# First-layer FFN moved to float32r matmuls with split high/low activations, processed in two token halves

A Trainium2 kernel in Tile, reviewed for correctness before it was run.

## The reference

~~~python
import numpy as np
import jax
import jax.numpy as jnp
def _softmax(x, axis=-1):
    return jax.nn.softmax(x, axis=axis)
def _gelu(x):
    return jax.nn.gelu(x, approximate=True)
def _silu(x):
    return jax.nn.silu(x)
def _sigmoid(x):
    return jax.nn.sigmoid(x)
def _layernorm(x, axis=-1, eps=1e-05):
    m = jnp.mean(x, axis=axis, keepdims=True)
    v = jnp.var(x, axis=axis, keepdims=True)
    return (x - m) / jnp.sqrt(v + eps)
def _scatter_add(tgt, idx, src, axis=0):
    return tgt.at[idx].add(src)
def _segment_sum(src, seg, n):
    return jax.ops.segment_sum(src, seg, n)
kernel_name = 'mk_prb_d2_jaxref_r8_9703f1'
def setup_inputs(seed: int=0):
    np.random.seed(seed)
    _w = jnp.asarray
    def _L0_attn_setup():
        import jax, jax.numpy as jnp
        import numpy as np
        D_MODEL = 512
        NUM_HEADS = 32
        HEAD_DIM = D_MODEL // NUM_HEADS
        Q_LAT = 12
        KV_LAT = 4
        B, S = (2, 256)
        key = jax.random.key(seed)
        ks = jax.random.split(key, 6)
        sc = lambda fan_in: 1.0 / np.sqrt(fan_in)
        return {'x': jax.random.normal(ks[0], (B, S, D_MODEL), jnp.float32), 'Wq_d': jax.random.normal(ks[1], (D_MODEL, Q_LAT), jnp.float32) * sc(D_MODEL), 'bq_d': jnp.zeros((Q_LAT,), jnp.float32), 'W_qk': jax.random.normal(ks[2], (Q_LAT, NUM_HEADS * KV_LAT), jnp.float32) * sc(Q_LAT), 'b_qk': jnp.zeros((NUM_HEADS * KV_LAT,), jnp.float32), 'Wkv_d': jax.random.normal(ks[3], (D_MODEL, KV_LAT), jnp.float32) * sc(D_MODEL), 'bkv_d': jnp.zeros((KV_LAT,), jnp.float32), 'Wv_u': jax.random.normal(ks[4], (KV_LAT, NUM_HEADS * HEAD_DIM), jnp.float32) * sc(KV_LAT), 'bv_u': jnp.zeros((NUM_HEADS * HEAD_DIM,), jnp.float32), 'Wo': jax.random.normal(ks[5], (NUM_HEADS * HEAD_DIM, D_MODEL), jnp.float32) * sc(NUM_HEADS * HEAD_DIM), 'bo': jnp.zeros((D_MODEL,), jnp.float32)}
    _L0_attn_in = _L0_attn_setup()
    def _L0_ffn_setup():
        import jax, jax.numpy as jnp
        import numpy as np
        HD, M = (512, 1792)
        key = jax.random.key(seed)
        k_x, k_g, k_u, k_d = jax.random.split(key, 4)
        scale = 1.0 / np.sqrt(HD)
        x = jax.random.normal(k_x, (4, 256, HD), dtype=jnp.float16)
        W_gate = jax.random.normal(k_g, (M, HD), dtype=jnp.float16) * jnp.float16(scale)
        W_up = jax.random.normal(k_u, (M, HD), dtype=jnp.float16) * jnp.float16(scale)
        W_down = jax.random.normal(k_d, (HD, M), dtype=jnp.float16) * jnp.float16(1.0 / np.sqrt(M))
        return {'x': x, 'W_gate': W_gate, 'W_up': W_up, 'W_down': W_down}
    _L0_ffn_in = _L0_ffn_setup()
    def _L1_attn_setup():
        import jax, jax.numpy as jnp
        import numpy as np
        from jax import lax
        H = 512
        DIN = 1024
        N = 16
        K = 4
        R = 32
        B_SZ = 2
        L = 256
        EPS = 1e-06
        def rmsnorm(x, w):
            return x * lax.rsqrt(jnp.mean(x * x, axis=-1, keepdims=True) + EPS) * w
        def _selective_scan(x, dt, A, Bm, Cm):
            xT = jnp.transpose(x, (2, 0, 1))
            dtT = jnp.transpose(dt, (2, 0, 1))
            BT = jnp.transpose(Bm, (2, 0, 1))
            CT = jnp.transpose(Cm, (2, 0, 1))
            def step(h, inp):
                x_t, dt_t, B_t, C_t = inp
                dA = jnp.exp(dt_t[..., None] * A)
                dBx = dt_t[..., None] * B_t[:, None, :] * x_t[..., None]
                h = dA * h + dBx
                y = jnp.einsum('bdn,bn->bd', h, C_t)
                return (h, y)
            h0 = jnp.zeros((x.shape[0], x.shape[1], A.shape[1]), dtype=x.dtype)
            _, ys = lax.scan(step, h0, (xT, dtT, BT, CT))
            return jnp.transpose(ys, (1, 2, 0))
        key = jax.random.key(seed)
        ks = jax.random.split(key, 8)
        hidden_states = jax.random.normal(ks[0], (B_SZ, L, H), dtype=jnp.float32)
        s = 0.02
        in_proj_w = jax.random.normal(ks[1], (H, 2 * DIN), dtype=jnp.float32) * s
        conv_w = jax.random.normal(ks[2], (DIN, K), dtype=jnp.float32) * 0.2
        conv_b = jax.random.normal(ks[3], (DIN,), dtype=jnp.float32) * 0.02
        x_proj_w = jax.random.normal(ks[4], (R + 2 * N, DIN), dtype=jnp.float32) * s
        dt_proj_w = jax.random.normal(ks[5], (DIN, R), dtype=jnp.float32) * s
        dt_bias = jax.random.normal(ks[6], (DIN,), dtype=jnp.float32) * 0.5 - 4.0
        A_log = jnp.log(jnp.broadcast_to(jnp.arange(1, N + 1, dtype=jnp.float32)[None, :], (DIN, N)))
        D_param = jnp.ones((DIN,), dtype=jnp.float32)
        out_proj_w = jax.random.normal(ks[7], (H, DIN), dtype=jnp.float32) * s
        dt_ln_w = jnp.ones((R,), dtype=jnp.float32)
        B_ln_w = jnp.ones((N,), dtype=jnp.float32)
        C_ln_w = jnp.ones((N,), dtype=jnp.float32)
        return dict(hidden_states=hidden_states, in_proj_w=in_proj_w, conv_w=conv_w, conv_b=conv_b, x_proj_w=x_proj_w, dt_proj_w=dt_proj_w, dt_bias=dt_bias, A_log=A_log, D_param=D_param, out_proj_w=out_proj_w, dt_ln_w=dt_ln_w, B_ln_w=B_ln_w, C_ln_w=C_ln_w)
    _L1_attn_in = _L1_attn_setup()
    def _L1_ffn_setup():
        import jax, jax.numpy as jnp
        import numpy as np
        R = 16
        ALPHA = 32
        SCALING = ALPHA / R
        E = 8
        TOP_K = 2
        key = jax.random.key(seed)
        ks = jax.random.split(key, 5)
        B, S, D = (4, 256, 512)
        x = jax.random.normal(ks[0], (B, S, D), dtype=jnp.float32)
        base_W = jax.random.normal(ks[1], (D, D), dtype=jnp.float32) * 0.02
        router_W = jax.random.normal(ks[2], (E, D), dtype=jnp.float32) * 0.02
        lora_A = jax.random.normal(ks[3], (E, D, R), dtype=jnp.float32) * 0.02
        lora_B = jax.random.normal(ks[4], (E, R, D), dtype=jnp.float32) * 0.02
        return {'x': x, 'base_W': base_W, 'router_W': router_W, 'lora_A': lora_A, 'lora_B': lora_B}
    _L1_ffn_in = _L1_ffn_setup()
    _d = {'L0_attn_x': _L0_attn_in['x'], 'L0_attn_Wq_d': _L0_attn_in['Wq_d'], 'L0_attn_bq_d': _L0_attn_in['bq_d'], 'L0_attn_W_qk': _L0_attn_in['W_qk'], 'L0_attn_b_qk': _L0_attn_in['b_qk'], 'L0_attn_Wkv_d': _L0_attn_in['Wkv_d'], 'L0_attn_bkv_d': _L0_attn_in['bkv_d'], 'L0_attn_Wv_u': _L0_attn_in['Wv_u'], 'L0_attn_bv_u': _L0_attn_in['bv_u'], 'L0_attn_Wo': _L0_attn_in['Wo'], 'L0_attn_bo': _L0_attn_in['bo'], 'L0_ffn_W_gate': _L0_ffn_in['W_gate'], 'L0_ffn_W_up': _L0_ffn_in['W_up'], 'L0_ffn_W_down': _L0_ffn_in['W_down'], 'L1_attn_in_proj_w': _L1_attn_in['in_proj_w'], 'L1_attn_conv_w': _L1_attn_in['conv_w'], 'L1_attn_conv_b': _L1_attn_in['conv_b'], 'L1_attn_x_proj_w': _L1_attn_in['x_proj_w'], 'L1_attn_dt_proj_w': _L1_attn_in['dt_proj_w'], 'L1_attn_dt_bias': _L1_attn_in['dt_bias'], 'L1_attn_A_log': _L1_attn_in['A_log'], 'L1_attn_D_param': _L1_attn_in['D_param'], 'L1_attn_out_proj_w': _L1_attn_in['out_proj_w'], 'L1_attn_dt_ln_w': _L1_attn_in['dt_ln_w'], 'L1_attn_B_ln_w': _L1_attn_in['B_ln_w'], 'L1_attn_C_ln_w': _L1_attn_in['C_ln_w'], 'L1_ffn_base_W': _L1_ffn_in['base_W'], 'L1_ffn_router_W': _L1_ffn_in['router_W'], 'L1_ffn_lora_A': _L1_ffn_in['lora_A'], 'L1_ffn_lora_B': _L1_ffn_in['lora_B']}
    _x0 = _d['L0_attn_x']
    _d['L0_attn_x'] = jax.random.normal(jax.random.fold_in(jax.random.key(seed), 1), (4, 256, 512), dtype=_x0.dtype)
    del _x0
    return _d
def reference(L0_attn_x, L0_attn_Wq_d, L0_attn_bq_d, L0_attn_W_qk, L0_attn_b_qk, L0_attn_Wkv_d, L0_attn_bkv_d, L0_attn_Wv_u, L0_attn_bv_u, L0_attn_Wo, L0_attn_bo, L0_ffn_W_gate, L0_ffn_W_up, L0_ffn_W_down, L1_attn_in_proj_w, L1_attn_conv_w, L1_attn_conv_b, L1_attn_x_proj_w, L1_attn_dt_proj_w, L1_attn_dt_bias, L1_attn_A_log, L1_attn_D_param, L1_attn_out_proj_w, L1_attn_dt_ln_w, L1_attn_B_ln_w, L1_attn_C_ln_w, L1_ffn_base_W, L1_ffn_router_W, L1_ffn_lora_A, L1_ffn_lora_B):
    def _L0_attn_ref(x, Wq_d, bq_d, W_qk, b_qk, Wkv_d, bkv_d, Wv_u, bv_u, Wo, bo):
        import jax, jax.numpy as jnp
        import numpy as np
        D_MODEL = 512
        NUM_HEADS = 32
        HEAD_DIM = D_MODEL // NUM_HEADS
        Q_LAT = 12
        KV_LAT = 4
        B, S = (2, 256)
        b, s, _ = x.shape
        C_q = x @ Wq_d + bq_d
        C_kv = x @ Wkv_d + bkv_d
        q = (C_q @ W_qk + b_qk).reshape(b, s, NUM_HEADS, KV_LAT)
        scores = jnp.einsum('bqhd,bkd->bhqk', q, C_kv) / jnp.sqrt(jnp.asarray(KV_LAT, x.dtype))
        attn = jax.nn.softmax(scores, axis=-1)
        V = (C_kv @ Wv_u + bv_u).reshape(b, s, NUM_HEADS, HEAD_DIM)
        out = jnp.einsum('bhqk,bkhd->bqhd', attn, V).reshape(b, s, NUM_HEADS * HEAD_DIM)
        return out @ Wo + bo
    def _L0_ffn_ref(x, W_gate, W_up, W_down):
        import jax, jax.numpy as jnp
        import numpy as np
        HD, M = (512, 1792)
        gate = jnp.einsum('bsh,mh->bsm', x, W_gate)
        up = jnp.einsum('bsh,mh->bsm', x, W_up)
        h = jax.nn.silu(gate) * up
        out = jnp.einsum('bsm,hm->bsh', h, W_down)
        return out
    def _L1_attn_ref(hidden_states, in_proj_w, conv_w, conv_b, x_proj_w, dt_proj_w, dt_bias, A_log, D_param, out_proj_w, dt_ln_w, B_ln_w, C_ln_w):
        import jax, jax.numpy as jnp
        import numpy as np
        from jax import lax
        H = 512
        DIN = 1024
        N = 16
        K = 4
        R = 32
        B_SZ = 2
        L = 256
        EPS = 1e-06
        def rmsnorm(x, w):
            return x * lax.rsqrt(jnp.mean(x * x, axis=-1, keepdims=True) + EPS) * w
        def _selective_scan(x, dt, A, Bm, Cm):
            xT = jnp.transpose(x, (2, 0, 1))
            dtT = jnp.transpose(dt, (2, 0, 1))
            BT = jnp.transpose(Bm, (2, 0, 1))
            CT = jnp.transpose(Cm, (2, 0, 1))
            def step(h, inp):
                x_t, dt_t, B_t, C_t = inp
                dA = jnp.exp(dt_t[..., None] * A)
                dBx = dt_t[..., None] * B_t[:, None, :] * x_t[..., None]
                h = dA * h + dBx
                y = jnp.einsum('bdn,bn->bd', h, C_t)
                return (h, y)
            h0 = jnp.zeros((x.shape[0], x.shape[1], A.shape[1]), dtype=x.dtype)
            _, ys = lax.scan(step, h0, (xT, dtT, BT, CT))
            return jnp.transpose(ys, (1, 2, 0))
        proj = hidden_states @ in_proj_w
        x, z = jnp.split(proj, 2, axis=-1)
        x = jnp.transpose(x, (0, 2, 1))
        z = jnp.transpose(z, (0, 2, 1))
        Lq = x.shape[-1]
        xp = jnp.pad(x, ((0, 0), (0, 0), (K - 1, 0)))
        xc = conv_b[None, :, None]
        for k in range(K):
            xc = xc + conv_w[None, :, k:k + 1] * xp[:, :, k:k + Lq]
        xc = jax.nn.silu(xc)
        ssm_p = jnp.einsum('bdl,ed->ble', xc, x_proj_w)
        dt_r = rmsnorm(ssm_p[..., :R], dt_ln_w)
        Bm = rmsnorm(ssm_p[..., R:R + N], B_ln_w)
        Cm = rmsnorm(ssm_p[..., R + N:], C_ln_w)
        dt = jnp.einsum('blr,dr->bdl', dt_r, dt_proj_w)
        dt = jax.nn.softplus(dt + dt_bias[None, :, None])
        A = -jnp.exp(A_log)
        Bm = jnp.transpose(Bm, (0, 2, 1))
        Cm = jnp.transpose(Cm, (0, 2, 1))
        ys = _selective_scan(xc, dt, A, Bm, Cm)
        y = (ys + D_param[None, :, None] * xc) * jax.nn.silu(z)
        return jnp.einsum('bdl,hd->blh', y, out_proj_w)
    def _L1_ffn_ref(x, base_W, router_W, lora_A, lora_B):
        import jax, jax.numpy as jnp
        import numpy as np
        R = 16
        ALPHA = 32
        SCALING = ALPHA / R
        E = 8
        TOP_K = 2
        base = jnp.einsum('bsd,od->bso', x, base_W)
        logits = jnp.einsum('bsd,ed->bse', x, router_W)
        probs = jax.nn.softmax(logits.astype(jnp.float32), axis=-1)
        top_vals, top_idx = jax.lax.top_k(probs, TOP_K)
        rw = top_vals / jnp.sum(top_vals, axis=-1, keepdims=True)
        w_dense = jnp.sum(jax.nn.one_hot(top_idx, E, dtype=rw.dtype) * rw[..., None], axis=-2).astype(x.dtype)
        mid = jnp.einsum('bsd,edr->bser', x, lora_A)
        mid = mid * w_dense[..., None]
        inc = jnp.einsum('bser,erd->bsd', mid, lora_B)
        return base + inc * SCALING
    x = L0_attn_x
    xn = _layernorm(x, axis=-1)
    x = x + _L0_attn_ref(xn, L0_attn_Wq_d, L0_attn_bq_d, L0_attn_W_qk, L0_attn_b_qk, L0_attn_Wkv_d, L0_attn_bkv_d, L0_attn_Wv_u, L0_attn_bv_u, L0_attn_Wo, L0_attn_bo) + _L0_ffn_ref(xn, L0_ffn_W_gate, L0_ffn_W_up, L0_ffn_W_down)
    xn = _layernorm(x, axis=-1)
    x = x + _L1_attn_ref(xn, L1_attn_in_proj_w, L1_attn_conv_w, L1_attn_conv_b, L1_attn_x_proj_w, L1_attn_dt_proj_w, L1_attn_dt_bias, L1_attn_A_log, L1_attn_D_param, L1_attn_out_proj_w, L1_attn_dt_ln_w, L1_attn_B_ln_w, L1_attn_C_ln_w) + _L1_ffn_ref(xn, L1_ffn_base_W, L1_ffn_router_W, L1_ffn_lora_A, L1_ffn_lora_B)
    return x
~~~

## The kernel before

This version passed the check below.

~~~python
from contextlib import ExitStack
import concourse.bass as bass
import concourse.tile as tile
from concourse import mybir
from concourse._compat import with_exitstack
F16 = mybir.dt.float16
F32 = mybir.dt.float32
AF = mybir.ActivationFunctionType
ALU = mybir.AluOpType
AX = mybir.AxisListType
PSUM = bass.MemoryType.PSUM
DRAM = bass.MemoryType.DRAM
P = 128
B, S, D = 4, 256, 512
T = B * S
NTB = T // P
HC = D // P
NH, KVL, QL = 32, 4, 12
M = 1792
MC = M // P
DIN, NST, KC, RK = 1024, 16, 4, 32
DC = DIN // P
NE, LR = 8, 16
NG = 4
LN_EPS = 1e-5
RMS_EPS = 1e-6
C_ID, C_REP, C_MK, C_MQ, C_REV, C_BLK, C_END = 0, 128, 256, 260, 264, 280, 344
V_CW, V_CB, V_DB, V_AL, V_D, V_END = 0, 4, 5, 6, 22, 23
@with_exitstack
def block_kernel(
    ctx: ExitStack,
    tc: tile.TileContext,
    x_d: bass.AP,
    cst_d: bass.AP,
    wlat_d: bass.AP,
    wqk_d: bass.AP,
    blat_d: bass.AP,
    wvt_d: bass.AP,
    wo_d: bass.AP,
    bo_d: bass.AP,
    wgu_d: bass.AP,
    wd_d: bass.AP,
    inx_d: bass.AP,
    inz_d: bass.AP,
    vec_d: bass.AP,
    xp_d: bass.AP,
    dtw_d: bass.AP,
    lnw_d: bass.AP,
    ow_d: bass.AP,
    base_d: bass.AP,
    rl_d: bass.AP,
    lb_d: bass.AP,
    out_d: bass.AP,
):
    nc = tc.nc
    mm = nc.tensor.matmul
    keep = ctx.enter_context(tc.tile_pool(name="keep", bufs=1))
    x = keep.tile([P, NTB, D], F32, name="x")
    for tb in range(NTB):
        (nc.sync if tb % 2 == 0 else nc.scalar).dma_start(
            x[:, tb, :], x_d[tb * P : (tb + 1) * P, :]
        )
    cst = keep.tile([P, C_END], F32, name="cst")
    nc.sync.dma_start(cst, cst_d)
    ident = cst[:, C_ID : C_ID + P]
    rep = cst[:, C_REP : C_REP + P]
    eps = keep.tile([P, 2], F32, name="eps")
    nc.vector.memset(eps[:, 0:1], LN_EPS)
    nc.vector.memset(eps[:, 1:2], RMS_EPS)
    def layernorm_T(tbs, pool, psum, dst, bufs):
        n = len(tbs)
        mv = pool.tile([P, n, 2], F32, tag="ln_mv", name="mv", bufs=2)
        for i, tb in enumerate(tbs):
            st = pool.tile([P, 6], F32, tag="ln_st", name="st", bufs=2)
            nc.vector.bn_stats(st, x[:, tb, :])
            nc.vector.bn_aggr(mv[:, i, :], st)
        rs = pool.tile([P, n], F32, tag="ln_rs", name="rs", bufs=2)
        nc.scalar.activation(rs, mv[:, :, 1], AF.Sqrt, bias=eps[:, 0:1])
        nc.vector.reciprocal(rs, rs)
        for i, tb in enumerate(tbs):
            xn = pool.tile([P, D], F32, tag="ln_xn", name="xn", bufs=bufs)
            nc.vector.tensor_scalar(
                xn, x[:, tb, :], mv[:, i, 0:1], rs[:, i : i + 1], ALU.subtract, ALU.mult
            )
            pt = psum.tile([P, HC, P], F32, tag="mm", name="pt")
            for hc in range(HC):
                nc.tensor.transpose(pt[:, hc, :], xn[:, hc * P : (hc + 1) * P], ident)
            out = dst[:, :, i * P : (i + 1) * P]
            if i % 2 == 0:
                nc.vector.tensor_copy(out, pt)
            else:
                nc.scalar.copy(out, pt)
    l0 = ctx.enter_context(ExitStack())
    ps0 = ExitStack()
    psmm = ps0.enter_context(tc.tile_pool(name="psmm", bufs=3, space=PSUM))
    pssc = ps0.enter_context(tc.tile_pool(name="pssc", bufs=2, space=PSUM))
    psav = ps0.enter_context(tc.tile_pool(name="psav", bufs=1, space=PSUM))
    att = ExitStack()
    ap1 = att.enter_context(tc.tile_pool(name="att", bufs=1, side="right"))
    wlat = ap1.tile([P, HC, QL + P], F32, name="wlat")
    nc.sync.dma_start(wlat, wlat_d)
    wqk = ap1.tile([QL, 1 + 2 * P], F32, name="wqk")
    nc.sync.dma_start(wqk, wqk_d)
    blat = ap1.tile([P, 3], F32, name="blat")
    nc.sync.dma_start(blat, blat_d)
    mat = l0.enter_context(tc.tile_pool(name="mat", bufs=1))
    m_att = mat.tile([P, 2, D], F32, name="m_att")
    with tc.tile_pool(name="fold", bufs=1) as fold:
        wvt = fold.tile([P, 4, P], F32, name="wvt")
        nc.scalar.dma_start(wvt, wvt_d)
        wo = fold.tile([P, 4, D], F32, name="wo")
        nc.scalar.dma_start(wo, wo_d)
        bo = fold.tile([1, D + P], F32, name="bo")
        nc.sync.dma_start(bo, bo_d)
        for hf in range(2):
            pm = psmm.tile([P, D], F32, tag="mm", name="pm")
            for c in range(2):
                mm(pm, lhsT=wvt[:, 2 * hf + c, :], rhs=wo[:, 2 * hf + c, :],
                   start=(c == 0), stop=(c == 1 and hf == 1))
            if hf == 0:
                mm(pm, lhsT=bo[:, D : D + P], rhs=bo[:, 0:D], start=False, stop=True)
            nc.vector.tensor_copy(m_att[:, hf, :], pm)
    ffn = l0.enter_context(tc.tile_pool(name="ffn", bufs=1))
    hT = ffn.tile([P, MC, T], F32, name="hT")
    wd = ffn.tile([P, MC, D], F32, name="wd")
    o8n = ffn.tile([P, 2, T], F32, name="o8n")
    xnT = ap1.tile([P, HC, T], F32, name="xnT")
    kT = ap1.tile([P, T], F32, name="kT")
    q8 = ap1.tile([P, 2, T], F32, name="q8")
    zk = ap1.tile([P, NTB, 56], F32, name="zk")
    nc.gpsimd.memset(zk, 0.0)
    mpl2 = []
    for i in range(2):
        t = ap1.tile([P, 2, 2, 4, 4, 8], F32, name=f"mpl{i}")
        nc.gpsimd.memset(t, 0.0)
        mpl2.append(t)
    for th in range(2):
        tok = slice(th * 512, (th + 1) * 512)
        layernorm_T(range(4 * th, 4 * th + 4), ap1, psmm, xnT[:, :, tok], 2)
        pc = psmm.tile([P, 512], F32, tag="mm", name="pc")
        for hc in range(HC):
            mm(pc[:QL, :], lhsT=wlat[:, hc, 0:QL], rhs=xnT[:, hc, tok],
               start=(hc == 0), stop=(hc == HC - 1))
        cq = ap1.tile([QL, 512], F32, tag="cq", name="cq", bufs=2)
        nc.scalar.activation(cq, pc[:QL, :], AF.Identity, bias=wqk[:, 0:1])
        pk = psmm.tile([P, 512], F32, tag="mm", name="pk")
        for hc in range(HC):
            mm(pk, lhsT=wlat[:, hc, QL:], rhs=xnT[:, hc, tok],
               start=(hc == 0), stop=(hc == HC - 1))
        nc.scalar.activation(kT[:, tok], pk, AF.Identity, bias=blat[:, 2:3])
        for hf in range(2):
            pq = psmm.tile([P, 512], F32, tag="mm", name="pq")
            mm(pq, lhsT=wqk[:, 1 + hf * P : 1 + (hf + 1) * P], rhs=cq, start=True, stop=True)
            nc.vector.tensor_scalar(
                q8[:, hf, tok], pq, blat[:, hf : hf + 1], 1.0 / KVL**0.5, ALU.add, ALU.mult
            )
        pz = psmm.tile([P, 4, 8], F32, tag="mm", name="pz")
        for i in range(4):
            nc.tensor.transpose(
                pz[:, i, :], kT[0:8, th * 512 + i * P : th * 512 + (i + 1) * P], ident[0:8, 0:8]
            )
        nc.vector.tensor_copy(zk[:, 4 * th : 4 * th + 4, 24:32], pz)
    def scores_max(b):
        kbd = ap1.tile([P, 4, S], F32, tag="kbd", name="kbd")
        for h4 in range(4):
            nc.vector.tensor_scalar_mul(
                kbd[:, h4, :], kT[:, b * S : (b + 1) * S], cst[:, C_MK + h4 : C_MK + h4 + 1]
            )
        mpl = mpl2[b % 2]
        for qb in range(2):
            q0 = b * S + qb * P
            for hf in range(2):
                for gp in range(2):
                    for hp in range(2):
                        sc = pssc.tile([P, 2, 512], F32, tag="sc", name="sc")
                        for j in range(2):
                            r0 = 32 * (2 * gp + j)
                            mm(sc[:, j, :], lhsT=q8[r0 : r0 + 32, hf, q0 : q0 + P],
                               rhs=kbd[r0 : r0 + 32, 2 * hp : 2 * hp + 2, :],
                               start=True, stop=True)
                        nc.vector.tensor_reduce(
                            mpl[:, qb, hf, 2 * gp : 2 * gp + 2, 2 * hp : 2 * hp + 2, 4],
                            sc.rearrange("p j (h k) -> p j h k", h=2), AX.X, ALU.max,
                        )
        return mpl
    def attend(b, mpl):
        pm = psmm.tile([P, 2, S], F32, tag="mm", name="pmT")
        for hf in range(2):
            for qb in range(2):
                nc.tensor.transpose(
                    pm[:, hf, qb * P : (qb + 1) * P],
                    mpl[:, qb, hf].rearrange("p g h r -> p (g h r)"), ident,
                )
        qm = ap1.tile([P, 2, S], F32, tag="qm", name="qm", bufs=1)
        nc.vector.tensor_tensor(qm, pm, q8[:, :, b * S : (b + 1) * S], ALU.add)
        qbd = []
        for hf in range(2):
            t = ap1.tile([P, 4, S], F32, tag="qbd", name="qbd", bufs=2)
            for h4 in range(4):
                nc.vector.tensor_scalar_mul(
                    t[:, h4, :], qm[:, hf, :], cst[:, C_MQ + h4 : C_MQ + h4 + 1]
                )
            qbd.append(t)
        av = psav.tile([P, 2, S], F32, tag="av", name="av")
        def weighted(hf, gp, c, hp, pe):
            for j in range(2):
                r0 = 32 * (2 * gp + j)
                for i in range(2):
                    h4 = 2 * hp + i
                    mm(av[r0 : r0 + 32, hf, :],
                       lhsT=zk[:, 2 * b + c, 24 - 8 * h4 : 56 - 8 * h4],
                       rhs=pe[:, j, i * S : (i + 1) * S],
                       start=(c == 0 and h4 == 0), stop=(c == 1 and h4 == 3))
        last = None
        for hf in range(2):
            for gp in range(2):
                for c in range(2):
                    for hp in range(2):
                        sc = pssc.tile([P, 2, 512], F32, tag="sc", name="scT")
                        k0 = b * S + c * P
                        for j in range(2):
                            r0 = 32 * (2 * gp + j)
                            mm(sc[:, j, :], lhsT=kT[r0 : r0 + 32, k0 : k0 + P],
                               rhs=qbd[hf][r0 : r0 + 32, 2 * hp : 2 * hp + 2, :],
                               start=True, stop=True)
                        pe = ap1.tile([P, 2, 512], F32, tag="pe", name="pe", bufs=2)
                        nc.scalar.activation(pe, sc, AF.Exp)
                        if last is not None:
                            weighted(*last)
                        last = (hf, gp, c, hp, pe)
        weighted(*last)
        return av
    def normalize(b, av):
        o8 = ap1.tile([P, 2, S], F32, tag="o8", name="o8")
        nc.scalar.copy(o8, av)
        pd = psmm.tile([P, 2, S], F32, tag="mm", name="pden")
        mm(pd.rearrange("p a b -> p (a b)"), lhsT=rep, rhs=o8.rearrange("p a b -> p (a b)"),
           start=True, stop=True)
        rd = ap1.tile([P, 2, S], F32, tag="rd", name="rd")
        nc.vector.reciprocal(rd, pd)
        nc.vector.tensor_tensor(o8n[:, :, b * S : (b + 1) * S], o8, rd, ALU.mult)
    def gate_up(m):
        wgu = ffn.tile([P, 2, HC, P], F32, tag="wgu", name="wgu", bufs=2)
        nc.gpsimd.dma_start(wgu, wgu_d[m])
        if m % 2 == 1:
            nc.gpsimd.dma_start(wd[:, m - 1 : m + 1, :], wd_d[:, m - 1 : m + 1, :])
        for th in range(2):
            tok = slice(th * 512, (th + 1) * 512)
            pg = psmm.tile([P, 512], F32, tag="mm", name="pg")
            for hc in range(HC):
                mm(pg, lhsT=wgu[:, 0, hc, :], rhs=xnT[:, hc, tok],
                   start=(hc == 0), stop=(hc == HC - 1))
            g = ffn.tile([P, 512], F32, tag="g", name="g", bufs=2)
            nc.scalar.activation(g, pg, AF.Silu)
            pu = psmm.tile([P, 512], F32, tag="mm", name="pu")
            for hc in range(HC):
                mm(pu, lhsT=wgu[:, 1, hc, :], rhs=xnT[:, hc, tok],
                   start=(hc == 0), stop=(hc == HC - 1))
            nc.vector.tensor_tensor(hT[:, m, tok], g, pu, ALU.mult)
    m = 0
    for b in range(B):
        mpl = scores_max(b)
        gate_up(m)
        av = attend(b, mpl)
        gate_up(m + 1)
        normalize(b, av)
        gate_up(m + 2)
        m += 3
    while m < MC:
        gate_up(m)
        m += 1
    att.close()
    w1 = ctx.enter_context(tc.tile_pool(name="w1", bufs=1, side="right"))
    inx = w1.tile([P, DC, HC, P], F32, name="inx")
    nc.sync.dma_start(inx, inx_d)
    vec = w1.tile([P, DC, V_END], F32, name="vec")
    nc.sync.dma_start(vec, vec_d)
    xpw = w1.tile([P, DC, 64], F32, name="xpw")
    nc.sync.dma_start(xpw, xp_d)
    lnw = w1.tile([64, 1], F32, name="lnw")
    nc.sync.dma_start(lnw, lnw_d)
    dtw = w1.tile([RK, DIN], F32, name="dtw")
    nc.sync.dma_start(dtw, dtw_d)
    inz = w1.tile([P, DC, HC, P], F32, name="inz")
    nc.sync.dma_start(inz, inz_d)
    bw = w1.tile([P, HC, D], F32, name="bw")
    nc.sync.dma_start(bw, base_d)
    rl = w1.tile([P, HC, NE + P], F32, name="rl")
    nc.sync.dma_start(rl, rl_d)
    lb = w1.tile([P, D], F32, name="lb")
    nc.sync.dma_start(lb, lb_d)
    ow = w1.tile([P, DC, D], F32, name="ow")
    nc.sync.dma_start(ow, ow_d)
    aneg = w1.tile([P, DC, NST], F32, name="aneg")
    nc.scalar.activation(aneg, vec[:, :, V_AL : V_AL + NST], AF.Exp)
    nc.vector.tensor_scalar_mul(aneg, aneg, -1.0)
    for tb in range(NTB):
        tok = slice(tb * P, (tb + 1) * P)
        po = psmm.tile([P, D], F32, tag="mm", name="po")
        for hf in range(2):
            mm(po, lhsT=o8n[:, hf, tok], rhs=m_att[:, hf, :], start=(hf == 0), stop=False)
        for m in range(MC):
            mm(po, lhsT=hT[:, m, tok], rhs=wd[:, m, :], start=False, stop=(m == MC - 1))
        nc.vector.tensor_tensor(x[:, tb, :], x[:, tb, :], po, ALU.add)
    ps0.close()
    l0.close()
    act = ctx.enter_context(tc.tile_pool(name="act", bufs=1))
    psmm = ctx.enter_context(tc.tile_pool(name="psmm1", bufs=3, space=PSUM))
    pss = ctx.enter_context(tc.tile_pool(name="pss", bufs=3, space=PSUM))
    psy = ctx.enter_context(tc.tile_pool(name="psy", bufs=2, space=PSUM))
    scr = ctx.enter_context(tc.tile_pool(name="scr", bufs=2, space=DRAM))
    decay = []
    for i in range(3):
        t = act.tile([P, NG, S], F32, name=f"decay{i}")
        nc.gpsimd.memset(t[:, :, 0:1], 0.0)
        decay.append(t)
    def normed(b):
        xn = act.tile([P, HC, S], F32, tag="xn1T", name="xn1T", bufs=2)
        layernorm_T((2 * b, 2 * b + 1), act, psmm, xn, 1)
        return xn
    def conv_pair(xn, xc, c0):
        px = psmm.tile([P, 2, S], F32, tag="mm", name="px")
        pad = act.tile([P, 2, KC - 1 + S], F32, tag="pad", name="pad")
        acc = act.tile([P, 2, S], F32, tag="acc", name="acc")
        nc.gpsimd.memset(pad[:, :, 0 : KC - 1], 0.0)
        for i in range(2):
            for hc in range(HC):
                mm(px[:, i, :], lhsT=inx[:, c0 + i, hc, :], rhs=xn[:, hc, :],
                   start=(hc == 0), stop=(hc == HC - 1))
        nc.scalar.copy(pad[:, :, KC - 1 :], px)
        for i in range(2):
            v = vec[:, c0 + i, :]
            nc.scalar.activation(acc[:, i, :], px[:, i, :], AF.Identity, bias=v[:, V_CB : V_CB + 1],
                                 scale=v[:, V_CW + KC - 1 : V_CW + KC])
            for k in range(KC - 1):
                nc.vector.scalar_tensor_tensor(
                    acc[:, i, :], pad[:, i, k : k + S], v[:, V_CW + k : V_CW + k + 1],
                    acc[:, i, :], ALU.mult, ALU.add,
                )
        nc.scalar.activation(xc[:, c0 : c0 + 2, :], acc, AF.Silu)
    def ssm_params(xc):
        pp = pss.tile([P, S], F32, tag="s", name="pp")
        for c in range(DC):
            mm(pp[:64, :], lhsT=xpw[:, c, :], rhs=xc[:, c, :], start=(c == 0), stop=(c == DC - 1))
        sp = act.tile([64, S], F32, tag="sp", name="sp")
        nc.vector.tensor_copy(sp, pp[:64, :])
        sq = act.tile([64, S], F32, tag="sq", name="sq")
        nc.scalar.activation(sq, sp, AF.Square)
        pq = pss.tile([P, S], F32, tag="s", name="pq1")
        mm(pq[:64, :], lhsT=cst[:64, C_BLK : C_BLK + 64], rhs=sq, start=True, stop=True)
        rs = act.tile([64, S], F32, tag="sq", name="rs1")
        nc.scalar.activation(rs, pq[:64, :], AF.Sqrt, bias=eps[:64, 1:2])
        nc.vector.reciprocal(rs, rs)
        nrm = act.tile([64, S], F32, tag="nrm", name="nrm", bufs=2)
        nc.vector.scalar_tensor_tensor(nrm, sp, lnw[:, 0:1], rs, ALU.mult, ALU.mult)
        bc = scr.tile([2 * NST, S], F32, tag="bc", name="bc")
        nc.sync.dma_start(bc, nrm[RK:, :])
        rows = []
        for g in range(NST // NG):
            pair = []
            for k in range(2):
                t = act.tile([P, NG, S], F32, tag=f"bc{g}{k}", name=f"bc{g}{k}")
                r0 = k * NST + g * NG
                nc.sync.dma_start(t, bc[r0 : r0 + NG, :].partition_broadcast(P))
                pair.append(t)
            rows.append(pair)
        return nrm, rows
    def gates(xn, c0):
        sz = act.tile([P, 2, S], F32, tag="sz", name="sz", bufs=2)
        pz = psmm.tile([P, 2, S], F32, tag="mm", name="pz1")
        for i in range(2):
            for hc in range(HC):
                mm(pz[:, i, :], lhsT=inz[:, c0 + i, hc, :], rhs=xn[:, hc, :],
                   start=(hc == 0), stop=(hc == HC - 1))
        nc.scalar.activation(sz, pz, AF.Silu)
        return sz
    def steps(nrm, xc, c0):
        pd = pss.tile([P, 2, S], F32, tag="s", name="pdt")
        u = act.tile([P, 2, S], F32, tag="u", name="u")
        dt = act.tile([P, 2, S], F32, tag="dt", name="dt", bufs=2)
        dg = act.tile([P, 2, P], F32, tag="dg", name="dg", bufs=2)
        for i in range(2):
            c = c0 + i
            db = vec[:, c, V_DB : V_DB + 1]
            mm(pd[:, i, :], lhsT=dtw[:, c * P : (c + 1) * P], rhs=nrm[0:RK, :],
               start=True, stop=True)
            nc.scalar.activation(u[:, i, :], pd[:, i, :], AF.Abs, bias=db)
            nc.scalar.activation(dt[:, i, :], pd[:, i, :], AF.Relu, bias=db)
            nc.gpsimd.tensor_scalar(
                dg[:, i, :], ident, vec[:, c, V_D : V_D + 1], 1.0, ALU.mult, ALU.mult
            )
        nc.scalar.preload_act_table_set("natural_log_exp_and_others")
        nc.scalar.activation(u, u, AF.Exp, scale=-1.0)
        lw = act.tile([P, 2, S], F32, tag="lw", name="lw")
        nc.scalar.activation(lw, u, AF.Ln, bias=1.0)
        e = act.tile([P, 2, S], F32, tag="e", name="e")
        nc.gpsimd.tensor_scalar(e, u, 1.0, -1.0, ALU.add, ALU.add)
        nc.gpsimd.tensor_tensor(e, u, e, ALU.subtract)
        nc.gpsimd.tensor_tensor(e, e, lw, ALU.add)
        nc.gpsimd.tensor_tensor(dt, dt, e, ALU.add)
        du = act.tile([P, 2, S], F32, tag="du", name="du", bufs=2)
        nc.gpsimd.tensor_tensor(du, dt, xc[:, c0 : c0 + 2, :], ALU.mult)
        return dt, du, dg
    turn = [0]
    def scan_chunk(rows, dt, du, dg, xc, sz, c):
        y = psy.tile([P, S], F32, tag="y", name="y")
        dt, du, dg = dt[:, c % 2, :], du[:, c % 2, :], dg[:, c % 2, :]
        mm(y, lhsT=dg, rhs=xc[:, c, :], start=True, stop=False)
        for g in range(NST // NG):
            da = decay[turn[0] % len(decay)]
            turn[0] += 1
            for n in range(NG):
                k = g * NG + n
                nc.scalar.activation(da[:, n, 1:], dt[:, 1:], AF.Exp,
                                     scale=aneg[:, c, k : k + 1])
            bx = act.tile([P, NG, S], F32, tag="bx", name="bx", bufs=3)
            nc.vector.tensor_tensor(
                bx, rows[g][0], du.unsqueeze(1).to_broadcast([P, NG, S]), ALU.mult
            )
            h = act.tile([P, NG, S], F32, tag="h", name="h", bufs=2)
            nc.vector.tensor_tensor_scan(
                h.rearrange("p n t -> p (n t)"), da.rearrange("p n t -> p (n t)"),
                bx.rearrange("p n t -> p (n t)"), 0.0, ALU.mult, ALU.add,
            )
            nc.vector.tensor_tensor(bx, h, rows[g][1], ALU.mult)
            for n in range(NG):
                mm(y, lhsT=ident, rhs=bx[:, n, :], start=False,
                   stop=(g == NST // NG - 1 and n == NG - 1))
        nc.vector.tensor_tensor(xc[:, c, :], y, sz[:, c % 2, :], ALU.mult)
    def experts(b, xn):
        ml = act.tile([P, 2, NE + P], F32, tag="ml", name="ml")
        for i in range(2):
            pr = pss.tile([P, S], F32, tag="s", name="pr")
            for hc in range(HC):
                mm(pr[:, : NE + P], lhsT=xn[:, hc, i * P : (i + 1) * P], rhs=rl[:, hc, :],
                   start=(hc == 0), stop=(hc == HC - 1))
            nc.scalar.copy(ml[:, i, :], pr[:, : NE + P])
        lg = ml[:, :, 0:NE]
        rev = cst[:, C_REV : C_REV + 2 * NE].rearrange("p (i e) -> p i e", e=NE)
        m1 = act.tile([P, 2], F32, tag="m1", name="m1")
        ex = act.tile([P, 2, NE], F32, tag="ex", name="ex")
        sel = act.tile([P, 2, NE], F32, tag="sel", name="sel")
        t = act.tile([P, 2, NE], F32, tag="t", name="t")
        m2 = act.tile([P, 2], F32, tag="m2", name="m2")
        def over(v):
            return v.unsqueeze(2).to_broadcast([P, 2, NE])
        nc.vector.tensor_reduce(m1, lg, AX.X, ALU.max)
        nc.vector.tensor_tensor(ex, lg, over(m1), ALU.subtract)
        nc.scalar.activation(ex, ex, AF.Exp)
        def first_of(out, val, best):
            nc.vector.tensor_reduce(best, val, AX.X, ALU.max)
            nc.vector.tensor_tensor(out, val, over(best), ALU.is_equal)
            nc.vector.tensor_tensor(out, out, rev, ALU.mult)
            nc.vector.tensor_reduce(m1, out, AX.X, ALU.max)
            nc.vector.tensor_tensor(out, out, over(m1), ALU.is_equal)
        first_of(sel, ex, m2)
        nc.vector.scalar_tensor_tensor(t, sel, -4.0, ex, ALU.mult, ALU.add)
        sel2 = act.tile([P, 2, NE], F32, tag="sel2", name="sel2")
        b2 = act.tile([P, 2], F32, tag="b2", name="b2")
        first_of(sel2, t, b2)
        nc.vector.tensor_tensor(sel, sel, sel2, ALU.add)
        nc.vector.tensor_tensor(sel, sel, ex, ALU.mult)
        nc.vector.tensor_tensor(m2, m2, b2, ALU.add)
        nc.vector.reciprocal(m2, m2)
        nc.vector.scalar_tensor_tensor(sel, sel, 2.0, over(m2), ALU.mult, ALU.mult)
        mid = act.tile([P, 2, NE, LR], F32, tag="mid", name="mid")
        for i in range(2):
            nc.vector.tensor_tensor(
                mid[:, i], ml[:, i, NE:].rearrange("p (e r) -> p e r", r=LR),
                sel[:, i, :].unsqueeze(2).to_broadcast([P, NE, LR]), ALU.mult,
            )
        pt = pss.tile([P, S], F32, tag="s", name="pt1")
        for i in range(2):
            nc.tensor.transpose(
                pt[:, i * P : (i + 1) * P], mid[:, i].rearrange("p e r -> p (e r)"), ident
            )
        mt = act.tile([P, S], F32, tag="mt", name="mt")
        nc.scalar.copy(mt, pt)
        for i in range(2):
            tb = 2 * b + i
            po = psmm.tile([P, D], F32, tag="mm", name="po1")
            mm(po, lhsT=mt[:, i * P : (i + 1) * P], rhs=lb, start=True, stop=False)
            for hc in range(HC):
                mm(po, lhsT=xn[:, hc, i * P : (i + 1) * P], rhs=bw[:, hc, :],
                   start=False, stop=(hc == HC - 1))
            nc.vector.tensor_tensor(x[:, tb, :], x[:, tb, :], po, ALU.add)
    def finish(b, yg):
        for i in range(2):
            tb = 2 * b + i
            po = psmm.tile([P, D], F32, tag="mm", name="po2")
            for c in range(DC):
                mm(po, lhsT=yg[:, c, i * P : (i + 1) * P], rhs=ow[:, c, :],
                   start=(c == 0), stop=(c == DC - 1))
            nc.vector.tensor_tensor(x[:, tb, :], x[:, tb, :], po, ALU.add)
            nc.sync.dma_start(out_d[tb * P : (tb + 1) * P, :], x[:, tb, :])
    def new_xc():
        return act.tile([P, DC, S], F32, tag="xc", name="xc", bufs=2)
    xn, xc = normed(0), new_xc()
    for c in range(0, DC, 2):
        conv_pair(xn, xc, c)
    nrm, rows = ssm_params(xc)
    ready = steps(nrm, xc, 0)
    for b in range(B):
        more = b + 1 < B
        if more:
            xn_next, xc_next = normed(b + 1), new_xc()
        for c in range(0, DC, 2):
            sz = gates(xn, c)
            now = ready
            if c + 2 < DC:
                ready = steps(nrm, xc, c + 2)
            if more and c < DC // 2:
                conv_pair(xn_next, xc_next, 2 * c)
                conv_pair(xn_next, xc_next, 2 * c + 2)
            if c == DC // 2:
                experts(b, xn)
                if more:
                    nrm_next, rows_next = ssm_params(xc_next)
            if more and c + 2 == DC:
                ready = steps(nrm_next, xc_next, 0)
            for i in range(2):
                scan_chunk(rows, *now, xc, sz, c + i)
        finish(b, xc)
        if more:
            xn, xc, nrm, rows = xn_next, xc_next, nrm_next, rows_next
def _layout(i):
    import numpy as np
    def f32(shape):
        return np.zeros(shape, np.float32)
    def chunked(w, n=P):
        return w.reshape(-1, n, w.shape[1]).transpose(1, 0, 2)
    row = np.arange(P)
    hh, r, h4 = row // 8, row % 8, (row // 8) % 4
    cst = f32((P, C_END))
    cst[:, C_ID : C_ID + P] = np.eye(P)
    cst[:, C_REP : C_REP + P] = (r[:, None] == 4) & (hh[:, None] == hh[None, :])
    mask = h4[:, None] == np.arange(4)[None, :]
    cst[:, C_MK : C_MK + 4] = mask
    cst[:, C_MQ : C_MQ + 4] = np.where(r[:, None] == 4, -1.0, 1.0) * mask
    cst[:, C_REV : C_REV + 2 * NE] = np.tile(np.arange(NE, 0, -1), 2)[None, :]
    for a, z in ((0, RK), (RK, RK + NST), (RK + NST, RK + 2 * NST)):
        cst[a:z, C_BLK + a : C_BLK + z] = 1.0 / (z - a)
    wlat = f32((D, QL + P))
    wlat[:, :QL] = i["L0_attn_Wq_d"]
    wqk = f32((QL, 1 + 2 * P))
    wqk[:, 0] = i["L0_attn_bq_d"]
    blat = f32((P, 3))
    w4 = i["L0_attn_W_qk"].reshape(QL, 2, 16, KVL)
    b4 = i["L0_attn_b_qk"].reshape(2, 16, KVL)
    for k in range(KVL):
        wlat[:, QL + k :: 8] = i["L0_attn_Wkv_d"][:, k : k + 1]
        wqk[:, 1 + k :: 8] = w4[:, :, :, k].reshape(QL, 32)
        blat[k::8, 0:2] = b4[:, :, k].T
        blat[k::8, 2] = i["L0_attn_bkv_d"][k]
    blat[4::8, 2] = 1.0
    blat[5::8, 2] = 1.0
    wvt = f32((NH, 16, 16, 8))
    wv = i["L0_attn_Wv_u"].reshape(KVL, NH, 16)
    for h in range(NH):
        wvt[h, :, h % 16, :KVL] = wv[:, h, :].T
        wvt[h, :, h % 16, KVL] = i["L0_attn_bv_u"][h * 16 : (h + 1) * 16]
    bo = f32((1, D + P))
    bo[0, :D] = i["L0_attn_bo"]
    bo[0, D + 5] = 1.0
    wgu = np.stack([i["L0_ffn_W_gate"], i["L0_ffn_W_up"]])
    wgu = wgu.reshape(2, MC, P, HC, P).transpose(1, 4, 0, 3, 2)
    w_in = i["L1_attn_in_proj_w"].reshape(HC, P, 2, DC, P).transpose(2, 1, 3, 0, 4)
    vec = np.concatenate(
        [i["L1_attn_conv_w"], i["L1_attn_conv_b"][:, None], i["L1_attn_dt_bias"][:, None],
         i["L1_attn_A_log"], i["L1_attn_D_param"][:, None]], axis=1,
    )
    lora_a = i["L1_ffn_lora_A"].transpose(1, 0, 2).reshape(D, NE * LR)
    return {
        "x": i["L0_attn_x"].reshape(T, D),
        "cst": cst,
        "wlat": chunked(wlat),
        "wqk": wqk,
        "blat": blat,
        "wvt": wvt.reshape(4, P, P).transpose(1, 0, 2),
        "wo": chunked(i["L0_attn_Wo"]),
        "bo": bo,
        "wgu": wgu,
        "wd": chunked(i["L0_ffn_W_down"].T),
        "inx": w_in[0],
        "inz": w_in[1],
        "vec": chunked(vec),
        "xp": chunked(i["L1_attn_x_proj_w"].T),
        "dtw": i["L1_attn_dt_proj_w"].T,
        "lnw": np.concatenate(
            [i["L1_attn_dt_ln_w"], i["L1_attn_B_ln_w"], i["L1_attn_C_ln_w"]]
        )[:, None],
        "ow": chunked(i["L1_attn_out_proj_w"].T),
        "base": chunked(i["L1_ffn_base_W"].T),
        "rl": chunked(np.concatenate([i["L1_ffn_router_W"].T, lora_a], axis=1)),
        "lb": i["L1_ffn_lora_B"].reshape(NE * LR, D),
    }
def kernel(**inputs):
    import numpy as np
    import concourse.bacc as bacc
    from concourse.bass_utils import run_bass_kernel_spmd
    laid = _layout({k: np.asarray(v) for k, v in inputs.items()})
    nc = bacc.Bacc("TRN2", target_bir_lowering=False, num_devices=1)
    arrays, args = {}, []
    for name, a in laid.items():
        a = np.ascontiguousarray(a)
        arrays[f"in_{name}"] = a
        args.append(
            nc.dram_tensor(f"in_{name}", a.shape, mybir.dt.from_np(a.dtype), kind="ExternalInput").ap()
        )
    args.append(nc.dram_tensor("out_0", (T, D), F32, kind="ExternalOutput").ap())
    with tile.TileContext(nc) as tc:
        block_kernel(tc, *args)
    r = run_bass_kernel_spmd(nc, [arrays], core_ids=[0])
    return r.results[0]["out_0"].reshape(B, S, D)
~~~

## The change

The gate, up and down products of the first FFN run as float32r matmuls instead of fp32 ones. The fp16 weights are loaded by casting DMA into float32r tiles. Each activation is split into a rounded high part and a float32r remainder, and both are accumulated in PSUM so that near-fp32 accuracy is kept. To make room for the doubled activations, the layer now works on 512 tokens at a time, with latents, attention, gate/up and down done per half. The second half's down projection still overlaps the loading of the second layer's weights.

~~~diff
--- before.py
+++ after.py
@@ -4,8 +4,9 @@
 from concourse import mybir
 from concourse._compat import with_exitstack
 F16 = mybir.dt.float16
 F32 = mybir.dt.float32
+F32R = mybir.dt.float32r
 AF = mybir.ActivationFunctionType
 ALU = mybir.AluOpType
 AX = mybir.AxisListType
 PSUM = bass.MemoryType.PSUM
@@ -66,9 +67,9 @@
     rep = cst[:, C_REP : C_REP + P]
     eps = keep.tile([P, 2], F32, name="eps")
     nc.vector.memset(eps[:, 0:1], LN_EPS)
     nc.vector.memset(eps[:, 1:2], RMS_EPS)
-    def layernorm_T(tbs, pool, psum, dst, bufs):
+    def layernorm_T(tbs, pool, psum, dst, bufs, split=None):
         n = len(tbs)
         mv = pool.tile([P, n, 2], F32, tag="ln_mv", name="mv", bufs=2)
         for i, tb in enumerate(tbs):
             st = pool.tile([P, 6], F32, tag="ln_st", name="st", bufs=2)
@@ -89,8 +90,12 @@
             if i % 2 == 0:
                 nc.vector.tensor_copy(out, pt)
             else:
                 nc.scalar.copy(out, pt)
+            if split is not None:
+                hi, lo = (t[:, :, i * P : (i + 1) * P] for t in split)
+                nc.scalar.copy(hi, pt)
+                nc.vector.tensor_tensor(lo, pt, hi.bitcast(F32), ALU.subtract)
     l0 = ctx.enter_context(ExitStack())
     ps0 = ExitStack()
     psmm = ps0.enter_context(tc.tile_pool(name="psmm", bufs=3, space=PSUM))
     pssc = ps0.enter_context(tc.tile_pool(name="pssc", bufs=2, space=PSUM))
@@ -120,12 +125,9 @@
             if hf == 0:
                 mm(pm, lhsT=bo[:, D : D + P], rhs=bo[:, 0:D], start=False, stop=True)
             nc.vector.tensor_copy(m_att[:, hf, :], pm)
     ffn = l0.enter_context(tc.tile_pool(name="ffn", bufs=1))
-    hT = ffn.tile([P, MC, T], F32, name="hT")
-    wd = ffn.tile([P, MC, D], F32, name="wd")
-    o8n = ffn.tile([P, 2, T], F32, name="o8n")
-    xnT = ap1.tile([P, HC, T], F32, name="xnT")
+    wd = ffn.tile([P, MC, D], F32R, name="wd")
     kT = ap1.tile([P, T], F32, name="kT")
     q8 = ap1.tile([P, 2, T], F32, name="q8")
     zk = ap1.tile([P, NTB, 56], F32, name="zk")
     nc.gpsimd.memset(zk, 0.0)
@@ -133,20 +135,24 @@
     for i in range(2):
         t = ap1.tile([P, 2, 2, 4, 4, 8], F32, name=f"mpl{i}")
         nc.gpsimd.memset(t, 0.0)
         mpl2.append(t)
-    for th in range(2):
+    def latents(th):
         tok = slice(th * 512, (th + 1) * 512)
-        layernorm_T(range(4 * th, 4 * th + 4), ap1, psmm, xnT[:, :, tok], 2)
+        xnT = ap1.tile([P, HC, 512], F32, tag="xnT", name="xnT")
+        xs = tuple(
+            ffn.tile([P, HC, 512], F32R, tag=f"x{n}", name=f"x{n}") for n in ("hi", "lo")
+        )
+        layernorm_T(range(4 * th, 4 * th + 4), ap1, psmm, xnT, 2, xs)
         pc = psmm.tile([P, 512], F32, tag="mm", name="pc")
         for hc in range(HC):
-            mm(pc[:QL, :], lhsT=wlat[:, hc, 0:QL], rhs=xnT[:, hc, tok],
+            mm(pc[:QL, :], lhsT=wlat[:, hc, 0:QL], rhs=xnT[:, hc, :],
                start=(hc == 0), stop=(hc == HC - 1))
         cq = ap1.tile([QL, 512], F32, tag="cq", name="cq", bufs=2)
         nc.scalar.activation(cq, pc[:QL, :], AF.Identity, bias=wqk[:, 0:1])
         pk = psmm.tile([P, 512], F32, tag="mm", name="pk")
         for hc in range(HC):
-            mm(pk, lhsT=wlat[:, hc, QL:], rhs=xnT[:, hc, tok],
+            mm(pk, lhsT=wlat[:, hc, QL:], rhs=xnT[:, hc, :],
                start=(hc == 0), stop=(hc == HC - 1))
         nc.scalar.activation(kT[:, tok], pk, AF.Identity, bias=blat[:, 2:3])
         for hf in range(2):
             pq = psmm.tile([P, 512], F32, tag="mm", name="pq")
@@ -159,8 +165,9 @@
             nc.tensor.transpose(
                 pz[:, i, :], kT[0:8, th * 512 + i * P : th * 512 + (i + 1) * P], ident[0:8, 0:8]
             )
         nc.vector.tensor_copy(zk[:, 4 * th : 4 * th + 4, 24:32], pz)
+        return xs
     def scores_max(b):
         kbd = ap1.tile([P, 4, S], F32, tag="kbd", name="kbd")
         for h4 in range(4):
             nc.vector.tensor_scalar_mul(
@@ -229,47 +236,70 @@
                             weighted(*last)
                         last = (hf, gp, c, hp, pe)
         weighted(*last)
         return av
-    def normalize(b, av):
+    def normalize(b, av, o8n):
         o8 = ap1.tile([P, 2, S], F32, tag="o8", name="o8")
         nc.scalar.copy(o8, av)
         pd = psmm.tile([P, 2, S], F32, tag="mm", name="pden")
         mm(pd.rearrange("p a b -> p (a b)"), lhsT=rep, rhs=o8.rearrange("p a b -> p (a b)"),
            start=True, stop=True)
         rd = ap1.tile([P, 2, S], F32, tag="rd", name="rd")
         nc.vector.reciprocal(rd, pd)
-        nc.vector.tensor_tensor(o8n[:, :, b * S : (b + 1) * S], o8, rd, ALU.mult)
-    def gate_up(m):
-        wgu = ffn.tile([P, 2, HC, P], F32, tag="wgu", name="wgu", bufs=2)
+        nc.vector.tensor_tensor(o8n[:, :, (b % 2) * S : (b % 2 + 1) * S], o8, rd, ALU.mult)
+    def gate_up(th, m, xs, hs):
+        wgu = ffn.tile([P, 2, HC, P], F32R, tag="wgu", name="wgu", bufs=3)
         nc.gpsimd.dma_start(wgu, wgu_d[m])
-        if m % 2 == 1:
+        if th == 0 and m % 2 == 1:
             nc.gpsimd.dma_start(wd[:, m - 1 : m + 1, :], wd_d[:, m - 1 : m + 1, :])
-        for th in range(2):
-            tok = slice(th * 512, (th + 1) * 512)
-            pg = psmm.tile([P, 512], F32, tag="mm", name="pg")
+        def product(k, name):
+            ps = psmm.tile([P, 512], F32, tag="mm", name=name)
             for hc in range(HC):
-                mm(pg, lhsT=wgu[:, 0, hc, :], rhs=xnT[:, hc, tok],
-                   start=(hc == 0), stop=(hc == HC - 1))
-            g = ffn.tile([P, 512], F32, tag="g", name="g", bufs=2)
-            nc.scalar.activation(g, pg, AF.Silu)
-            pu = psmm.tile([P, 512], F32, tag="mm", name="pu")
-            for hc in range(HC):
-                mm(pu, lhsT=wgu[:, 1, hc, :], rhs=xnT[:, hc, tok],
-                   start=(hc == 0), stop=(hc == HC - 1))
-            nc.vector.tensor_tensor(hT[:, m, tok], g, pu, ALU.mult)
-    m = 0
-    for b in range(B):
-        mpl = scores_max(b)
-        gate_up(m)
-        av = attend(b, mpl)
-        gate_up(m + 1)
-        normalize(b, av)
-        gate_up(m + 2)
-        m += 3
-    while m < MC:
-        gate_up(m)
-        m += 1
+                for j in range(2):
+                    mm(ps, lhsT=wgu[:, k, hc, :], rhs=xs[j][:, hc, :],
+                       start=(hc == 0 and j == 0), stop=(hc == HC - 1 and j == 1))
+            return ps
+        pg = product(0, "pg")
+        g = ffn.tile([P, 512], F32, tag="g", name="g", bufs=2)
+        nc.scalar.activation(g, pg, AF.Silu)
+        pu = product(1, "pu")
+        nc.vector.tensor_tensor(g, g, pu, ALU.mult)
+        nc.gpsimd.tensor_copy(hs[0][:, m, :], g)
+        nc.vector.tensor_tensor(hs[1][:, m, :], g, hs[0][:, m, :].bitcast(F32), ALU.subtract)
+    def down(th, hs, o8n):
+        for i in range(4):
+            tb = 4 * th + i
+            po = psmm.tile([P, D], F32, tag="mm", name="po")
+            for hf in range(2):
+                mm(po, lhsT=o8n[:, hf, i * P : (i + 1) * P], rhs=m_att[:, hf, :],
+                   start=(hf == 0), stop=False)
+            for m in range(MC):
+                for j in range(2):
+                    mm(po, lhsT=hs[j][:, m, i * P : (i + 1) * P], rhs=wd[:, m, :],
+                       start=False, stop=(m == MC - 1 and j == 1))
+            nc.vector.tensor_tensor(x[:, tb, :], x[:, tb, :], po, ALU.add)
+    for th in range(2):
+        xs = latents(th)
+        o8n = ffn.tile([P, 2, 512], F32, tag="o8n", name="o8n")
+        hs = tuple(
+            ffn.tile([P, MC, 512], F32R, tag=f"h{n}", name=f"h{n}") for n in ("hi", "lo")
+        )
+        m = 0
+        for b in (2 * th, 2 * th + 1):
+            mpl = scores_max(b)
+            for _ in range(2):
+                gate_up(th, m, xs, hs)
+                m += 1
+            av = attend(b, mpl)
+            for _ in range(3):
+                gate_up(th, m, xs, hs)
+                m += 1
+            normalize(b, av, o8n)
+            for _ in range(2):
+                gate_up(th, m, xs, hs)
+                m += 1
+        if th == 0:
+            down(th, hs, o8n)
     att.close()
     w1 = ctx.enter_context(tc.tile_pool(name="w1", bufs=1, side="right"))
     inx = w1.tile([P, DC, HC, P], F32, name="inx")
     nc.sync.dma_start(inx, inx_d)
@@ -293,16 +323,9 @@
     nc.sync.dma_start(ow, ow_d)
     aneg = w1.tile([P, DC, NST], F32, name="aneg")
     nc.scalar.activation(aneg, vec[:, :, V_AL : V_AL + NST], AF.Exp)
     nc.vector.tensor_scalar_mul(aneg, aneg, -1.0)
-    for tb in range(NTB):
-        tok = slice(tb * P, (tb + 1) * P)
-        po = psmm.tile([P, D], F32, tag="mm", name="po")
-        for hf in range(2):
-            mm(po, lhsT=o8n[:, hf, tok], rhs=m_att[:, hf, :], start=(hf == 0), stop=False)
-        for m in range(MC):
-            mm(po, lhsT=hT[:, m, tok], rhs=wd[:, m, :], start=False, stop=(m == MC - 1))
-        nc.vector.tensor_tensor(x[:, tb, :], x[:, tb, :], po, ALU.add)
+    down(1, hs, o8n)
     ps0.close()
     l0.close()
     act = ctx.enter_context(tc.tile_pool(name="act", bufs=1))
     psmm = ctx.enter_context(tc.tile_pool(name="psmm1", bufs=3, space=PSUM))
~~~

## The check

The check is the build for the chip, then a run in the instruction-level simulator with its race detector on. The run must end, and the outputs must be finite and agree with the reference within bounds. The ways it can end:

A. it passes
B. a data race: two accesses to the same memory (SBUF, PSUM or DRAM) that nothing orders, a PSUM bank conflict among them
C. a semaphore race: a wait that different increments can meet, or an increment or clear that is not ordered with a wait and can change what the wait sees
D. deadlock or hang: instructions wait on each other for ever, whether the build finds the cycle, the simulator stops, or the run times out
E. NaN or inf turns up in an output or on the way
F. wrong values: finite, but they differ from the reference by more than the check allows
G. a read of memory that was never written or still holds another tile's data, or an access out of bounds
H. the build refuses the kernel: no space, an operand or instruction that the hardware rules do not allow, or a check of the builder such as low-precision accumulation
I. the chip stops the program with an error

## The review, before the run

**SBUF space (least trusted).** Bytes per partition, with small tiles rounded up to 32:

- `keep`: x 16384, cst 1376, eps 32, in all 17792.
- `mat`: 4096.
- `ffn` after the change:
  - `wd` 28672
  - `xhi` + `xlo` 16384
  - `hhi` + `hlo` 57344
  - `wgu` with `bufs=3` 12288
  - `g` 4096
  - `o8n` 4096
  - total 122880, against 106496 before
- `att` after the change: 64704, because `xnT` halves to 8192.

During attention this makes 17792 + 4096 + 122880 + 64704 = 209472. The Trainium skill's "SBUF — State Buffer" page gives 224 KiB less 16 KiB of descriptor scratch, so about 208 KiB (212992) is usable. This phase fits with about 3.5 KB to spare.

The tighter phase comes next. `att.close()` is followed by opening `w1` on the right side, while `l0` (`mat` and `ffn`) stays open until after `down(1, hs, o8n)`. `w1` holds:

- `inx`, `inz` and `ow`: 3 × 16384
- `bw` 8192, `dtw` 4096, `rl` 2176
- `xpw` 2048, `lb` 2048
- `vec` 736, `aneg` 512, `lnw` 32

That is 68992. The sum is 17792 + 4096 + 122880 + 68992 = 213760, which is 768 over. The left stack ends at 144768 and the right one would begin at about 144000. The old version needed 197376 here.

The last phase of the old kernel calibrates the limit. `keep` + `w1` + `act` is 17792 + 68992 + 124544 = 211328, and it built. There `layernorm_T` is called with `bufs=1`; a second `ln_xn` buffer would give 213376, just past 212992. This agrees with the documented limit. A `wgu` with two buffers would have come to 209664.

**DMA dtype.** `wgu_d` and `wd_d` are fp16 in DRAM. A cast needs the GpSimd queue, and both loads use `nc.gpsimd.dma_start`. An fp16 weight should lose nothing in the wider format. Safe.

**Split numerics.** `nc.scalar.copy(hi, pt)` writes a float32r tile. The remainder is `pt` minus `hi.bitcast(F32)`, so it follows the rounding actually stored. The hidden activation does the same with `hs[0]` and `hs[1]`. Both parts are accumulated, so the error should stay small enough for the router's top-2 choice. Latents and attention stay fp32.

**PSUM.** `psmm` takes 3 banks, `pssc` 4 and `psav` 1, which is 8 as before. `product` starts only at `hc == 0 and j == 0` and stops only on the last pair. `down` starts on `o8n` and continues with `start=False`, over the same full output. The mixed fp32 and float32r group raises no `has_written` question.

**Indices.** Batches 2·th and 2·th+1 cover exactly tokens th·512 to th·512+511. `zk` blocks 2b+c lie in the four that `latents(th)` filled. `o8n` is addressed by `b % 2`, and `down` reads it at `i * P`. Gate/up runs 2+3+2 per batch, so 14 = MC per half. `wd` is fully loaded by odd `m` in half 0 and reused in half 1.

**Reuse and order.** `xhi`/`xlo`, `hhi`/`hlo`, `o8n` and `xnT` have one slot each. Half 1 writes them only after half 0's readers finish. The half-1 `pt` tiles follow half 0's `pg`, `pu` and `po` in tag order, and none of those wait on half 1. No slot cycle appears. `latents(1)` reads x blocks 4–7 while `down(0)` writes 0–3, so they are disjoint; `down(1)` follows those reads. The framework orders these accesses.

**Engine rules.** GpSimd copies only SBUF `g`; `pt` and `pu` are read by VectorE and ScalarE. Each VectorE op has at most one PSUM input, and its operands start at partition 0. Safe.

The remaining doubt is whether the builder's limit is exactly 208 KiB, and whether float32r writes by every engine are accepted.

Chances: A 21%, B 1%, C 1%, D 3%, E 1%, F 4%, G 1%, H 67%, I 1%.

Forecast: H

## The result

The version was refused by the build.

~~~text
ValueError: Not enough space for pool "w1" with 67.375 kb per partition, max_allocated=0 in MemoryType.SB. There was 66.46875 kb per partition left
  Pool allocated at kernel.py:303
  line 635, in kernel: block_kernel(tc, *args)
~~~

## The repair

A later version passed the same check. Against the failing version:

~~~diff
--- before.py
+++ after.py
@@ -247,15 +247,18 @@
         nc.vector.reciprocal(rd, pd)
         nc.vector.tensor_tensor(o8n[:, :, (b % 2) * S : (b % 2 + 1) * S], o8, rd, ALU.mult)
     def gate_up(th, m, xs, hs):
-        wgu = ffn.tile([P, 2, HC, P], F32R, tag="wgu", name="wgu", bufs=3)
-        nc.gpsimd.dma_start(wgu, wgu_d[m])
+        wgu = []
+        for k in range(2):
+            t = ffn.tile([P, HC, P], F32R, tag="wgu", name="wgu", bufs=5)
+            nc.gpsimd.dma_start(t, wgu_d[m, :, k])
+            wgu.append(t)
         if th == 0 and m % 2 == 1:
             nc.gpsimd.dma_start(wd[:, m - 1 : m + 1, :], wd_d[:, m - 1 : m + 1, :])
         def product(k, name):
             ps = psmm.tile([P, 512], F32, tag="mm", name=name)
             for hc in range(HC):
                 for j in range(2):
-                    mm(ps, lhsT=wgu[:, k, hc, :], rhs=xs[j][:, hc, :],
+                    mm(ps, lhsT=wgu[k][:, hc, :], rhs=xs[j][:, hc, :],
                        start=(hc == 0 and j == 0), stop=(hc == HC - 1 and j == 1))
             return ps
         pg = product(0, "pg")
~~~

## Which parts matter

Each of these was run through the same check:

- only the part of the repair at lines 258 to 258 (from `mm(ps, lhsT=wgu[:, k, hc, :], rhs=xs[j][:, hc, :],`) of the failing version: was refused by the build ("AssertionError: matmul contraction dimension (K) mismatch: lhsT has 2, rhs has 128 /   line 635, in kernel: block_kernel(tc, *args) /   line 290, in block_kernel: gate_up(th, m, xs, hs)")

## Why

The fault is a space budget exceeded in one phase of the kernel. `att.close()` releases the attention pool, and the next line opens `w1` with `side="right"`. The pools `mat` and `ffn` are still open then, because `l0.close()` comes only after `down(1, hs, o8n)`. So `keep`, `mat`, `ffn` and `w1` must fit in one partition together.

**What `w1` needs, in bytes per partition:**

- `inx`, `inz`, `ow`: 3 × 16384
- `bw` 8192, `dtw` 4096, `rl` 2176
- `xpw` 2048, `lb` 2048
- `vec` 736, `aneg` 512, `lnw` 32

The sum is 68992, which is exactly the 67.375 kb of the message. The message says 66.46875 kb was left, or 68064 bytes. The pool is short by 928 bytes.

**What the change did to `ffn`.** It grew from 106496 to 122880 bytes, a rise of 16384:

- The new `xhi` and `xlo` tiles add 16384.
- `wgu` going from `bufs=2` to `bufs=3` adds 4096.
- `o8n` at half the tokens gives back 4096.
- `hT` (57344) is replaced by `hhi` and `hlo`, which together are again 57344.

The saving from `xnT`, which halves, falls in the `att` pool. That pool is already closed when `w1` opens, so the saving does not help here. Without the extra 16384 bytes, 84448 would have been left and `w1` would have fitted, as it did in the earlier version.

**The repair.** The lines that remove the fault are those that replace the `wgu` tile:

- Before: `ffn.tile([P, 2, HC, P], F32R, tag="wgu", name="wgu", bufs=3)`, 3 × 4096 = 12288 bytes.
- After: `ffn.tile([P, HC, P], F32R, tag="wgu", name="wgu", bufs=5)`, 5 × 2048 = 10240 bytes.

This frees 2048 bytes, so 70112 are left against 68992 needed, with 1120 to spare. It is a real cut in memory and silences no check. Five half tiles still leave room for two whole gate/up pairs and one half more.

The loop over `k`, the load `nc.gpsimd.dma_start(t, wgu_d[m, :, k])` and the operand `lhsT=wgu[k][:, hc, :]` only follow from splitting the tile into a list. They free nothing by themselves.

The run of the operand line alone confirms that it depends on the split. On the undivided tile, `wgu[k]` indexes the partition axis, and the remaining `[:, hc, :]` takes the size-2 axis as the contraction. The tool then reports `lhsT has 2, rhs has 128`. That refusal arises in `gate_up`, ahead of `w1` in the code, so this run says nothing about space.

By the same arithmetic, keeping the whole tile with `bufs=2` would free 4096 bytes and also fit (not run).

**Not settled.** A hand count of the left side gives 17792 + 4096 + 122880 = 144768. From 212992 usable bytes that would leave 68224, which is 160 more than the tool reports. Whether the limit is slightly lower or some tile slightly larger is not shown. The verdict does not depend on it.

## On a chip

The limit is real: the Trainium skill's "SBUF — State Buffer" page gives 224 KiB of active memory per partition on trn2, less 16 KiB for DMA-descriptor scratch. If such a layout were forced through, `w1` would have to overlap live `ffn` data or that scratch, but the build refuses it and no program reaches the chip. The overlap is an inference from that page and the tile sizes; nothing was run on a chip.

## The review in hindsight

The review forecast the right letter and named the right pool. The deciding step was to look past the attention phase: "`att.close()` is followed by opening `w1` on the right side, while `l0` (`mat` and `ffn`) stays open until after `down(1, hs, o8n)`". The attention phase fits by its count, and stopping there would have missed the overflow.

Its figure for `w1`, 68992 bytes, matches the tool's 67.375 kb to the byte.

One number was slightly off. It put the overflow at "768 over"; the message gives 928. The 160 bytes between them are unexplained by its count, and it was right to leave some doubt about the exact limit. Using the old last phase, which it counted at 211328 and which had built, as a lower bound on the limit was a sound way to narrow that doubt. The further remark on a second `ln_xn` buffer was not evidence, since nothing shows why `bufs=1` was chosen.

## What to carry to other kernels

When a change adds or deepens buffers, add up every pool that is open at each point where a new pool opens, and not only at the phase that was edited. Once a pool has closed, a saving in it no longer pays for growth in one that stays open. A ring of smaller tiles, here five half tiles for three whole ones, can recover the bytes while keeping loads ahead of use, but every operand that indexes the old tile must change with it.
